# A change to a kernel

A Trainium2 kernel in raw Bass. Each change is traced through the code before it is run; then its result is given, and at the end why.

## The inputs

From the reference program:

~~~python
kernel_name = 'mk_perceiver_d1_seqx_r2_6412f3'
~~~

The reference program's inputs, by name, type and shape:

~~~text
x: float32 [1, 512, 1024]
ctx_512: float32 [1, 8192, 256]
L0_xattn_Wq: float32 [1024, 1024]
L0_xattn_Wkv_expand: float32 [2048, 256]
L0_xattn_Wout: float32 [1024, 1024]
L0_attn_w_gate: float32 [5632, 1024]
L0_attn_norm_gate: float32 [1024]
L0_attn_w_down: float32 [1024, 2816]
L0_attn_norm_down: float32 [2816]
L0_ffn_rms_weight: float32 [1024]
L0_ffn_router_w: float32 [1024, 8]
L0_ffn_w_gate: float32 [8, 1024, 512]
L0_ffn_w_up: float32 [8, 1024, 512]
L0_ffn_w_down: float32 [8, 512, 1024]
L0_ffn_sw_gate: float32 [1024, 512]
L0_ffn_sw_up: float32 [1024, 512]
L0_ffn_sw_down: float32 [512, 1024]
~~~

## The kernel

This version passes the check below. Parts that the changes do not touch are left out, as marked.

~~~python
from contextlib import ExitStack
import concourse.bass as bass
from concourse import mybir
P = 128
TOK, DM, LAT = 512, 1024, 256
NT = TOK // P
KD = DM // P
KL = LAT // P
NH, HD = 16, 64
NPAIR = NH // 2
FB, KB = 2816, 22
GC, GW = 11, 256
NE, FE, KE = 8, 512, 4
# ... lines 14 to 16 left out
NS = 3
R = 160
TAIL_R = R - P
MAXT = NS + NE + (2 * TOK - 1) // R
XT_TILES = MAXT + 2
HEAD = ((0, 0), (0, 1), (0, 2), (1, 0), (1, 1), (1, 2), (0, 3), (1, 3))
BLK0 = NS - 1
GATHER = (XT_TILES - BLK0) * R
DRAM_TILES = MAXT + NT + 2
NZERO = (XT_TILES - NS) * R // (P // 2)
TB = (0, 1)
# ... lines 28 to 34 stand in the diff
YB = ((6, 0), (1, 2), (4, 5), (3, 7))
ZB = (0, 1, 4, 3)
WQA = 6
WARM = 20
HGRP = ((0, 8), (8, 16), (16, 22))
WO_ORDER = (0, 1, 3, 2)
M_FIRST = (2, 3, 4, 5, 0, 1)
LAST = ((8, 0), (8, 1), (9, 0), (9, 1), (10, 0), (10, 1), (8, 2), (8, 3), (9, 2), (9, 3), (10, 2), (10, 3))
DORD = (0, 2, 1, 3, 4, 5, 6, 7, 8, 9, 10)
RORD = (0, 2, 1, 3, 4, 5, 6, 7, 8, 9, 10)
HTB = ((2, 3, 2), (2, 3, 2), (2, 3, 4), (5, 4, 2))
# ... lines 46 to 58 left out
def program(nc, x, ctxT, wv, wqk, wo, wbit, n_gate, n_down, n_rms, wrt, wmoe, out, rows_dram):
    es = ExitStack()
    with es:
# ... lines 62 to 148 left out
        last = Region(a.at)
        ZERO = last("ZERO", [P, DM // 2], f32)
# ... lines 151 to 165 left out
        TD2 = b("TD2", [P, KB - 16, DM], bf16)
        HQT = [b(f"HQT{s}", [P, KB, P], bf16) for s in range(2)]
# ... lines 168 to 180 left out
        WH, WL = [None] * 3, [None] * 3
        WH[1:] = [c(f"WH{m}", [P, RAW * 2], f32r) for m in (1, 2)]
        HTH = c("HTH", [P, KE, P], f32r)
        HTL = c("HTL", [P, KE, P], f32r)
        SI = c("SI", [P, FE], f32)
        XT = nc.alloc_sbuf_tensor_at("XT", [P, KD, TAIL_R], f32, offset=HTH.manual_sbuf_range[0] + 4 * KE * 2 * R)
        assert c.at == HB.manual_sbuf_range[0]
        WH[0] = c("WH0", [P, RAW * 2], f32r)
        WL[0] = c("WL0", [P, RAW * 2], f32r)
        EX = c("EX", [P, KD, 2, R], f32r)
# ... lines 191 to 196 left out
        WL[1:] = [c(f"WL{m}", [P, RAW * 2], f32r) for m in (1, 2)]
# ... lines 198 to 202 left out
        HE = Region(a.at)("HE", [P, FE], f32)
# ... lines 204 to 219 left out
        H3T = [r(f"H3T{t}", [P, KD, P], f32) for t in range(2)]
        H3T += [nc.alloc_sbuf_tensor_at(f"H3T{t}", [P, KD, P], f32, offset=T.manual_sbuf_range[0])
# ... lines 222 to 228 left out
        bank = [BK[i // 3][:, i % 3 * 512:i % 3 * 512 + 512] if i < 6 else BK[i - 4][:, :] for i in range(8)]
        S = {}
        def s(name):
            if name not in S:
                S[name] = sem(name)
            return S[name]
        for n in ("const", "v_eps", "sqrt", "ln",
                  "x_in0", "x_in1", "x_in2", "x_in3", "ctx_in", "ctx_in2", "norm_in",
                  "xn", "xn_a", "wq_pe", "xt_pe", "xt_hi", "xt_lo", "ct_hi", "ct_lo", "wv_hi", "wv_lo", "v_pe", "v_ev", "wv_in",
                  "wq_hi", "wq_a", "q_pe", "k_pe", "q_hi", "q_lo", "k_hi", "k_lo", "vp_hi", "vp_lo", "s_pe",
                  "nmax", "exp", "rsum", "pn", "t_pe", "pt_hi", "pt_lo", "av_pe", "ot_hi", "ot_lo",
# ... lines 240 to 246 stand in the diff
            s(n)
        in_a = [sem(f"raw_a{j}") for j in range(5)]
        free_a = [sem(f"free_a{j}") for j in range(5)]
        in_x = [sem(f"raw_x{j}") for j in range(2)]
        sum_x = [sem(f"sum_x{j}") for j in range(2)]
        in_b = [sem(f"raw_b{j}") for j in range(4)]
        in_c = [sem(f"raw_c{j}") for j in range(6)]
        free_c = [sem(f"free_c{j}") for j in range(6)]
        blk = es.enter_context(nc.Block())
        def r3(ap, n):
            return ap.rearrange("p (a b) -> p a b", a=n)
        def three(e, dst, pairs, first, last):
            m, n = None, len(pairs)
            for i, (sh, sl, mh, ml) in enumerate(pairs):
                for j, (st, mv) in enumerate(((sh, mh), (sh, ml), (sl, mh))):
                    m = e.matmul(dst, st, mv, start=first and i == 0 and j == 0, stop=last and i == n - 1 and j == 2)
            return m
        def highs(e, dst, pairs, first=True):
            for i, (sh, mh, ml) in enumerate(pairs):
                e.matmul(dst, sh, mh, start=first and i == 0, stop=False)
# ... lines 267 to 290 left out
        def group_of(e, gi):
            e_n = CNT[0:1, bass.ds(gi, 1)] if not isinstance(gi, int) else CNT[0:1, gi:gi + 1]
            e_t = CNT[0:1, bass.ds(gi + 10, 1)] if not isinstance(gi, int) else CNT[0:1, gi + 10:gi + 11]
            return e.value_load(e_n, min_val=1, max_val=NT), e.value_load(e_t, min_val=NS, max_val=MAXT - 1)
        def waits(e, *pairs):
            at = [(s(n) if isinstance(n, str) else n, v if isinstance(v, int) else e.snap(v)) for n, v in pairs]
            for sm, v in at:
                e.wait_ge(sm, v)
# ... lines 299 to 334 left out
        def _(e):
# ... lines 336 to 425 left out
            def group_loads(gi, first):
                for j in (1, 2, 3, 0, 4, 5) if first else range(6):
                    if first and j < 4:
                        e.wait_ge(s("ternd"), DORD.index((10, 5, 6, 7)[j]) + 1)
                    elif first:
                        e.wait_ge(s("d_pe"), 2 * NT)
                    else:
                        e.wait_ge(free_c[j], gi)
                    e.dma_start(RC[j][:, :], wmoe[bass.ds(gi * 6 + j, 1), :, :].rearrange("a p n -> p (a n)"))\
# ... lines 435 to 438 left out
            e.wait_ge(s("cnt"), 1)
            e.wait_ge(s("zero"), 16 * NZERO)
            e.wait_ge(s("h3"), NT)
            total = e.value_load(CNT[0:1, 31:32], min_val=NS + NE, max_val=MAXT)
            row = e.snap((total - BLK0) * R)
            e.dma_start(rows_dram[bass.ds(row, P), :], H3[:, NS, :]).then_inc(s("x_in3"), 16)
# ... lines 445 to 452 left out
            e.wait_ge(s("et_lo"), 3 * NS + 1)
            e.dma_start(XY[XTAIL, :], rows_dram[2 * R + P:3 * R, :]).then_inc(s("e_in"), 16)
            def store(t):
                row, tail = e.snap((t - NS) * R), e.snap((t - NS) * R + P)
                waits(e, ("ys_a", t + 1), ("ys_d", t + 1), ("y_st", t * 32 + 32))
                e.dma_start(rows_dram[bass.ds(row, P), :], YS[:, :]).then_inc(s("y_st"), 16)
                e.dma_start(rows_dram[bass.ds(tail, TAIL_R), :], XY[YTAIL, :]).then_inc(s("y_st"), 16)
            def tile(t):
                row, tail = e.snap((t - NS + 3) * R), e.snap((t - NS + 3) * R + P)
                store(t)
                e.wait_ge(s("et_pe"), t * 2 + 4)
                e.dma_start(XG[:, :], rows_dram[bass.ds(row, P), :]).then_inc(s("e_in"), 16)
                e.dma_start(XY[XTAIL, :], rows_dram[bass.ds(tail, TAIL_R), :]).then_inc(s("e_in"), 16)
            with e.Fori(1, NE) as gi:
                group_loads(gi + 1, False)
                n, t0 = group_of(e, gi)
                with e.Fori(0, n) as i:
                    tile(t0 + i)
            for j in range(6):
                e.wait_ge(free_c[j], NE + 1)
# ... lines 473 to 477 left out
            waits(e, ("y_st", total * 32 + 64), ("e_in", total * 32 + 64))
# ... lines 479 to 488 left out
        def _(e):
# ... lines 490 to 505 left out
            def zero_rows(half):
                src = rows_dram[bass.ds(half * (P // 2) + R * (NS - BLK0), P // 2), :]
                e.dma_start(src.rearrange("a (u v) -> (a u) v", u=2), ZERO[:, :]).then_inc(s("zero"), 16)
# ... lines 509 to 542 left out
            def wo_lo(m):
                e.wait_ge(s("wo_hi"), WO_ORDER.index(m) + 1)
                e.tensor_tensor(WOL[m][:, :, :], r3(RA[WO_SLOTS[m]][:, :], 2), WOH[m][:, :, :].bitcast(f32),
# ... lines 546 to 560 left out
            own["pool"] = Own(e, "pself")
            def newton(n):
# ... lines 563 to 566 left out
                for step in range(3):
# ... lines 568 to 571 left out
                    if step < 2:
# ... lines 573 to 586 left out
            e.wait_ge(s("slots"), 1)
            e.wait_ge(s("h3"), NT)
            e.wait_ge(s("zero"), 16 * NZERO)
            for k in range(2):
                for t in range(NT):
                    e.indirect_dma_start(rows_dram[0:GATHER, :], bass.IndirectOffsetOnAxis(ap=SLOT[:, k, t:t + 1], axis=0),
                                         H3[:, t, :], None).then_inc(s("scat"), 16)
            e.wait_ge(s("scat"), 16 * 2 * NT)
            e.sem_inc(s("rows"), 1)
            with e.Fori(2, NE + 1) as gi:
                waits(e, ("m_hi", gi * 6 + 6))
                at = slice(RAW, 2 * RAW)
                e.tensor_tensor(WL[2][:, at], RC[5][:, :], WH[2][:, at].bitcast(f32), ALU.subtract).then_inc(free_c[5], 1)
            for j in range(4):
                e.wait_ge(free_c[j], NE + 2)
# ... lines 602 to 608 left out
        def _(e):
# ... lines 610 to 627 left out
            def rows_t_lo(t):
                for q in range(2):
                    n = 2 * t + q
                    e.wait_ge(s("xt_hi"), n + 1)
                    e.tensor_tensor(XTL[:, 4 * q:4 * q + 4, t * P:t * P + P], r3(bank[2 + n % 4], 4),
# ... lines 633 to 694 left out
            def wo_lo(m):
                e.wait_ge(s("wo_hi"), WO_ORDER.index(m) + 1)
                e.tensor_tensor(WOL[m][:, :, :], r3(RA[WO_SLOTS[m]][:, :], 2), WOH[m][:, :, :].bitcast(f32),
# ... lines 698 to 783 left out
            def block_stats(u, t, n, at, width):
                waits(e, ("h", n + 9))
                e.bn_stats(BH[:, t, bass.ds(u, 1), :].rearrange("p a b -> p (a b)"), HB[:, t, bass.ds(at, width)])\
                    .then_inc(s("hst"), 1)
            def unit_max(u, at, width, t0=0, t1=NT):
                waits(e, ("hnd", u * 4 + t1))
# ... lines 790 to 868 left out
            def hidden_integers(t, k0=0, k1=KB):
# ... lines 870 to 874 left out
            def second_residual(t):
# ... lines 876 to 880 left out
                ins.then_inc(s("x3"), 1)
            def split(gi, m, qs=(0, 1)):
                for q in qs:
                    j = 2 * m + q
                    e.wait_ge(s("m_hi"), gi * 6 + (M_FIRST[j] if isinstance(gi, int) and gi == 1 else j) + 1)
                    e.tensor_tensor(WL[m][:, q * RAW:q * RAW + RAW], RC[j][:, :],
                                    WH[m][:, q * RAW:q * RAW + RAW].bitcast(f32), ALU.subtract)\
                        .then_inc(free_c[j], 1)
            def rows_lo(t):
                for q in range(2):
                    e.wait_ge(s("et_hi"), t * 3 + q + 1)
                    e.tensor_tensor(EX[:, 4 * q:4 * q + 4, 1, 0:P], r3(bank[4 + q], 4),
                                    EX[:, 4 * q:4 * q + 4, 0, 0:P].bitcast(f32), ALU.subtract).then_inc(s("et_lo"), 1 + q)
            def tail_rows(t, to=XT):
                waits(e, ("e_in", t * 32 + 32))
                for j in range(4):
                    at = slice(TAIL_R * j, TAIL_R * j + TAIL_R)
                    ins = e.transpose(to[at, :, :], r3(XY[XTAIL, :], KD)[:, :, at])
                ins.then_inc(s("et_lo"), 1)
            def first_rows_lo():
                e.wait_ge(s("et_hi"), NS * 3 + 1)
                e.tensor_tensor(EX[:, :, 1, P:R], XT0[:, :, :], EX[:, :, 0, P:R].bitcast(f32), ALU.subtract)
                for q in range(2):
                    ks = slice(4 * q, 4 * q + 4)
                    e.wait_ge(s("x_in1"), 17 + q)
                    e.tensor_tensor(EX[:, ks, 1, 0:P], r3(bank[TB_FIRST[q]], 4), XH0[:, ks, :].bitcast(f32),
                                    ALU.subtract).then_inc(s("et_lo"), 1)
            def routed_lo(t, at=TB):
                for q in range(2):
                    ks = slice(4 * q, 4 * q + 4)
                    e.wait_ge(s("et_hi"), t * 3 + q + 1)
                    ins = e.tensor_tensor(EX[:, ks, 1, 0:P], r3(bank[at[q]], 4), EX[:, ks, 0, 0:P].bitcast(f32), ALU.subtract)
                    if q == 0:
                        ins.then_inc(s("et_lo"), 1)
                e.wait_ge(s("et_hi"), t * 3 + 3)
                e.tensor_tensor(EX[:, :, 1, P:R], XT[:, :, :], EX[:, :, 0, P:R].bitcast(f32), ALU.subtract)\
                    .then_inc(s("et_lo"), 1)
            def gate_sum(t, q):
                waits(e, ("gate_a", t * 3 + q + 1))
                v = SR[:, 2 * q:2 * q + 2, :]
                e.tensor_tensor(v, routed_columns(2 * q, 2, 0), v, ALU.add).then_inc(s("hsum"), 1)
            def routed_product(t):
                waits(e, ("gate_a", t * 3 + 3))
                for n, (f, m) in enumerate(((0, 2), (2, 1), (3, 1))):
                    waits(e, ("up_pe", t * 4 + f + m))
# ... lines 926 to 928 left out
                    waits(e, ("hsum", t * 5 + n + 3))
# ... lines 930 to 934 left out
            def routed_hidden_lo(t, q):
                ks = slice(2 * q, 2 * q + 2)
                e.wait_ge(s("ht_hi"), t * 2 + q + 1)
                e.tensor_tensor(HX[:, ks, R:R + TAIL_R], SR[:, ks, P:R], HX[:, ks, P:R].bitcast(f32), ALU.subtract)
                e.tensor_tensor(HX[:, ks, R + TAIL_R:2 * R], SR[:, ks, 0:P], HX[:, ks, 0:P].bitcast(f32), ALU.subtract)\
                    .then_inc(s("ht_lo"), 1)
            def hidden_product(t):
                waits(e, ("gate_a", t * 3 + 3), ("up_pe", t * 4 + 4))
# ... lines 943 to 945 left out
                if isinstance(t, int) and t == 0:
                    e.wait_ge(s("pos_pe"), 1)
                    e.tensor_copy(POS[:, :], bank[7][:, 64:104]).then_inc(s("pos_rd"), 1)
            def hidden_lo(t, hi=HTH, lo=HTL):
                for q in range(2):
                    e.wait_ge(s("ht_hi"), t * 2 + q + 1)
                    e.tensor_tensor(lo[:, 2 * q:2 * q + 2, :], r3(bank[6 + q][:, 0:256], 2),
# ... lines 953 to 956 left out
            def shared_tile(t):
                hidden(t)
                rows_lo(t + 1)
            def shared_result(t, n, at=2):
                waits(e, ("y2_pe", n + 2))
                for q in range(2):
                    v = XRES[:, t, q * 512:q * 512 + 512]
                    ins = e.tensor_tensor(v, bank[at + q], v, ALU.add)
                ins.then_inc(s("ys_d"), 1)
            def result(t):
                waits(e, ("y2_pe", t + 1), ("y_st", t * 32 + 32))
                e.tensor_copy(YS[:, 512:1024], bank[AB[1]])
                waits(e, ("ys_a", t + 1))
                for q in range(2):
# ... lines 971 to 979 stand in the diff
                e.sem_inc(s("v_eps"), 1)
                veps[0] += 1
                o(e.scalar_tensor_tensor(out=H3[:, t, :], in0=XRES[:, t, :], scalar=col(1)[:, one], in1=NR[:, :],
                                         op0=ALU.add, op1=ALU.mult))
                inv_sqrt(e, col(2)[:, one], col(3)[:, one], col(5)[:, one], veps[0])
                e.sem_inc(s("ln"), 1)
            for n in range(6):
                last_block(n)
                last_stats(n)
                if n == 2:
# ... lines 990 to 1003 left out
            for ks in HGRP:
                hidden_integers(1, *ks)
# ... lines 1006 to 1017 left out
            down_clamp(9)
            last_maximum(4, 2, 8 * GW, 3 * GW, 27)
            down_clamp(10)
            hidden_scale(2, 8, 5)
            for ks in HGRP:
                hidden_integers(2, *ks)
            down_scale(0)
            second_residual(0)
            down_scale(2)
            hidden_integers(3)
            e.wait_ge(s("x3"), 1)
# ... lines 1029 to 1047 stand in the diff
            e.wait_ge(s("lg_pe"), NT)
            e.wait_ge(s("zero"), 16 * NZERO)
            e.tensor_copy(HE[0:8, :], bank[7][0:8, :]).then_inc(s("lgs"), 1)
            split(0, 2, (1,))
            e.wait_ge(s("lgt_pe"), 1)
            o(e.tensor_copy(LG[:, :, :], bank[7][:, 0:32].rearrange("p (a b) -> p a b", a=NT)))
            for t in range(NT):
                ins = e.max(M8[:, t, :], LG[:, t, :])
            o(ins)
            for t in range(NT):
                ins = e.max_index(I8[:, t, :], M8[:, t, :], LG[:, t, :])
            o(ins)
            o(e.tensor_copy(I8F[:, :, :], I8[:, :, :]))
            e.tensor_tensor(E1[:, :, :], M8[:, :, 1:2], M8[:, :, 0:1], ALU.subtract).then_inc(s("top"), 1)
# ... lines 1062 to 1067 left out
            e.wait_ge(s("pos_rd"), 1)
# ... lines 1069 to 1080 left out
            e.tensor_copy(CNT[:, :], CTF[0:1, :]).then_inc(s("cnt"), 1)
# ... lines 1082 to 1089 left out
            e.tensor_scalar(SLOT[:, :, :].rearrange("p a b -> p (a b)"), SLF[:, :], float(-BLK0 * R), None, ALU.add)\
                .then_inc(s("slots"), 1)
            e.sem_inc(s("ys_d"), NS - 1)
            e.wait_ge(s("e1"), 1)
# ... lines 1094 to 1097 left out
            rows_lo(2)
            shared_result(0, NS - 1)
            split(1, 2)
            tail_rows(NS, XT0)
            split(1, 0, (0,))
            first_rows_lo()
            hidden_product(NS - 1)
            split(1, 0, (1,))
# ... lines 1106 to 1108 left out
            split(1, 1)
# ... lines 1110 to 1118 left out
            def split_most(gi):
                for m in range(3):
                    split(gi, m, (0, 1) if m < 2 else (0,))
            e.wait_ge(s("cnt"), 1)
            with e.Fori(1, NE) as gi:
                n, t0 = group_of(e, gi)
                with e.Fori(0, n) as i:
                    tile(t0 + i)
                split_most(gi + 1)
# ... lines 1128 to 1131 left out
            split(NE + 1, 0)
            result(total)
            split(NE + 1, 1)
            split(NE + 1, 2)
# ... lines 1136 to 1147 left out
            waits(e, ("ys_d", total + 2))
            routed(1)
            routed(2, "ys_d")
            waits(e, ("ys_d", total + 3), ("y2_pe", total + 3))
# ... lines 1152 to 1157 left out
            waits(e, ("y2_pe", total + 4))
# ... lines 1159 to 1164 left out
        def _(e):
            e.preload_act_table(ACT.Sqrt)
            def context_hi(m):
                e.wait_ge(s(("ctx_in", "ctx_in2")[m]), 16)
                e.activation(CTH[:, m, :], CTX[:, m, :], ACT.Copy).then_inc(s("ct_hi"), 1)
            def value_weights(m, q):
                e.wait_ge((s("wv_in"), in_a[0])[m], 16)
                cs = slice(q * 512, q * 512 + 512)
                e.activation(WVH[:, m, cs], RA[0][:, m * DM + q * 512:m * DM + q * 512 + 512], ACT.Copy)\
# ... lines 1174 to 1180 left out
            def v_evac(n):
                q, t = 1 - n // NT, n % NT
                e.wait_ge(s("v_pe"), n + 1)
                e.activation(V[:, t, q * 512:q * 512 + 512], bank[VB[q][t]], ACT.Copy).then_inc(s("v_ev"), 1)
# ... lines 1185 to 1188 left out
            def xt_evac(t):
                for q in range(2):
                    n = 2 * t + q
                    e.wait_ge(s("xt_pe"), n + 1)
                    e.activation(XTH[:, 4 * q:4 * q + 4, t * P:t * P + P], r3(bank[2 + n % 4], 4), ACT.Copy)\
# ... lines 1194 to 1197 left out
            for q, at in enumerate((slice(0, WQA * P), slice(WQA * P, STRIP))):
                if q == 0:
                    e.wait_ge(in_x[1], 16)
                e.activation(WQH[:, :, :].rearrange("p a b -> p (a b)")[:, at], RX[1][:, at], ACT.Copy)\
# ... lines 1202 to 1212 left out
            def absum_kept(j, chunk, n, last):
                if last:
                    e.wait_ge(*last)
# ... lines 1216 to 1218 left out
            def k_split(c):
                e.wait_ge(s("k_pe"), c + 1)
                e.activation(KH[:, :], bank[7], ACT.Copy).then_inc(s("k_hi"), 1)
            def q_split(c):
                e.wait_ge(s("q_pe"), c + 1)
                e.activation(QH[:, :], bank[6], ACT.Copy, scale=HD ** -0.5).then_inc(s("q_hi"), 1)
            def values_hi(c):
                e.activation(VH[:, :, 0:3:2, :], V[:, :, bass.ds(c * P, P)].rearrange("p t (a b) -> p t a b", a=2),
                             ACT.Copy).then_inc(s("vp_hi"), 1)
# ... lines 1228 to 1235 left out
            def probs_hi(c):
                for h in range(2):
                    e.wait_ge(s("t_pe"), c * 2 + h + 1)
                    e.activation(PTH[h][:, :], STR[h][:, 0:STRIP], ACT.Copy).then_inc(s("pt_hi"), 1)
            def out_hi(c):
                e.wait_ge(s("av_pe"), c + 1)
                e.activation(OTH[:, bass.ds(c, 1), :].rearrange("p a n -> p (a n)"), bank[7], ACT.Copy)\
# ... lines 1243 to 1254 left out
            def wo_hi(m):
                j = WO_SLOTS[m]
                e.wait_ge(in_a[j], 16 * WO_IN[m])
                e.activation(WOH[m][:, :, :], r3(RA[j][:, :], 2), ACT.Copy).then_inc(s("wo_hi"), 1)
# ... lines 1259 to 1290 left out
            def rows_out(t):
                e.wait_ge(s("zt_pe"), t + 1)
                e.activation(XQ[:, :, t * P:t * P + P], r3(bank[ZB[t]].bitcast(bf16), 8), ACT.Copy)\
                    .then_inc(s("xq"), 1)
            def rounded(j, use):
                if not isinstance(use, int) or use:
                    e.wait_ge(in_b[j], use * 16)
                e.activation(RB16[j], RB[j][:, :], ACT.Copy, scale=SW[:, 0:1]).then_inc(s("rnd"), 1)
            def rounded_down(i):
# ... lines 1300 to 1304 left out
                e.activation(raw[:, :].bitcast(i16)[:, 0:RAW], raw[:, :], ACT.Copy, scale=SW[:, 1:2])\
# ... lines 1306 to 1333 left out
            def head_block(n):
# ... lines 1335 to 1337 left out
                elif n == 0:
# ... lines 1339 to 1349 left out
            def gate_block(c, t):
                n = 4 * c + t
                waits(e, ("g_pe", n + 2), ("h", n + 5))
# ... lines 1353 to 1370 left out
            def last_block(n):
                c, t = LAST[n]
                waits(e, ("g_pe", 32 + n + 2), ("h", 8 + 32 + n - 4 + 1))
# ... lines 1374 to 1379 left out
            def hidden_t(t, qs=(0, 1, 2)):
                for q in qs:
                    k0, k1 = HGRP[q]
                    e.wait_ge(s("ht_pe"), 3 * t + q + 1)
                    e.activation(HQT[(t + 1) % 2][:, k0:k1, :], r3(bank[HTB[t][q]].bitcast(bf16)[:, 0:P * (k1 - k0)], k1 - k0),
                                 ACT.Copy).then_inc(s("hqt"), 1)
            def split(gi, t0, ms=(0, 1, 2), qs=(0, 1)):
                for m in ms:
                    if t0 is not None:
                        e.wait_ge(s(("gate_pe", "up_pe", "y2_pe")[m]), t0 + 1 if m == 2 else t0 * (2, 4)[m])
                    for q in qs:
                        e.wait_ge(in_c[2 * m + q], gi * 16 + 16)
                        e.activation(WH[m][:, q * RAW:q * RAW + RAW], RC[2 * m + q][:, :], ACT.Copy)\
                            .then_inc(s("m_hi"), 1)
            def router_root(t):
                root(e, col(2)[:, t:t + 1], col(3)[:, t:t + 1])
            def router_scale(t):
                e.wait_ge(s("ln"), t + 2)
                e.activation(H3[:, t, :], H3[:, t, :], ACT.Copy, scale=col(5)[:, t:t + 1]).then_inc(s("h3"), 1)
            def router_rows(t):
# ... lines 1400 to 1407 stand in the diff
            hidden_t(0, (2,))
            e.wait_ge(s("ternd"), DORD.index(3) + 1)
            hidden_t(1)
            rounded_down(8)
            rounded_down(9)
            rounded_down(10)
            hidden_t(2)
# ... lines 1415 to 1423 stand in the diff
                    e.activation(EX[:, 4 * q:4 * q + 4, 0, 0:P], r3(bank[4 + q], 4), ACT.Copy).then_inc(s("et_hi"), 1 + q)
            def first_rows_hi():
                e.wait_ge(s("et_lo"), NS * 3 + 1)
                e.activation(EX[:, :, 0, P:R], XT0[:, :, :], ACT.Copy).then_inc(s("et_hi"), 1)
                for q in range(2):
                    e.wait_ge(s("et_pe"), NS * 2 + q + 1)
                    e.activation(XH0[:, 4 * q:4 * q + 4, :], r3(bank[TB_FIRST[q]], 4), ACT.Copy).then_inc(s("x_in1"), 1)
                e.wait_ge(s("up_pe"), NS * 4)
                for q in range(2):
                    e.wait_ge(s("et_lo"), NS * 3 + 2 + q)
                    e.activation(EX[:, 4 * q:4 * q + 4, 0, 0:P], r3(bank[TB_FIRST[q]], 4), ACT.Copy).then_inc(s("et_hi"), 1)
            def routed_hi(t, at=TB):
                for q in range(2):
                    e.wait_ge(s("et_pe"), t * 2 + q + 1)
# ... lines 1438 to 1456 stand in the diff
                for q in range(2):
                    ins = e.activation(XY[YTAIL, q * 512:q * 512 + 512], bank[6 + q][XTAIL, :], ACT.Copy)
                ins.then_inc(s("ys_a"), 1)
            def hidden(t, n, hi=HTH):
                e.wait_ge(s("gate_pe"), t * 2 + 2)
                e.activation(SI[:, :], bank[0], ACT.Silu).then_inc(s("gate_a"), 3)
                if n == NS - 1:
                    split(1, NS, (0,))
                    first_rows_hi()
                for q in range(2):
                    e.wait_ge(s("ht2_pe"), n * 2 + q + 1)
                    e.activation(hi[:, 2 * q:2 * q + 2, :], r3(bank[6 + q][:, 0:256], 2), ACT.Copy)\
                        .then_inc(s("ht_hi"), 1)
                if n < NS - 1:
                    rows_hi(t + 1)
            def tile(t):
                result(t)
                for q in range(2):
                    waits(e, ("gate_pe", t * 2 + q + 1))
                    e.activation(SR[:, 2 * q:2 * q + 2, :], routed_columns(2 * q, 2, 1), ACT.Copy)\
                        .then_inc(s("gate_a"), 1)
                for q in range(2):
                    ks = slice(2 * q, 2 * q + 2)
                    waits(e, ("hsum", t * 5 + q + 1))
                    ins = e.activation(SR[:, ks, :], SR[:, ks, :], ACT.Silu)
                ins.then_inc(s("gate_a"), 1)
                for q in range(2):
                    ks = slice(2 * q, 2 * q + 2)
                    e.wait_ge(s("eh"), t * 2 + q + 1)
                    e.activation(HX[:, ks, 0:R], SR[:, ks, :], ACT.Copy).then_inc(s("ht_hi"), 1)
                routed_hi(t + 1)
            hidden(0, 0)
            e.wait_ge(s("top"), 1)
            e.activation(WT[:, 1, :], E1[:, :, :].rearrange("p a b -> p (a b)"), ACT.Exp).then_inc(s("e1"), 1)
            hidden(1, 1, HT1H)
            split(1, NS, (2,))
# ... lines 1493 to 1495 left out
            split(1, NS, (1,))
            e.wait_ge(s("ys_d"), NS)
            e.wait_ge(s("ht_lo"), 2 * NS)
            e.wait_ge(s("cnt"), 1)
            with e.Fori(1, NE) as gi:
                n, t0 = group_of(e, gi)
                with e.Fori(0, n) as i:
                    tile(t0 + i)
                split(gi + 1, t0 + n)
# ... lines 1505 to 1508 left out
            split(NE + 1, total, (0,))
            split(NE + 1, total, (1,), (0,))
            result(total)
            split(NE + 1, total, (1,), (1,))
            split(NE + 1, total, (2,))
            hidden(total, NS)
        @blk.tensor
        def _(e):
# ... lines 1517 to 1553 left out
            def part(ks, hi, lo, at):
                return [(WQH[:, at + k, :], WQL[:, at + k, :], hi[:, k, :], lo[:, k, :]) for k in ks]
# ... lines 1556 to 1569 left out
            def scores(c):
                for h in range(2):
                    for col, n, first in MBLK:
                        e.matmul(STR[h][:, col:col + n], IDB[:, :], MASK[:, 0:n], start=first, stop=False,
# ... lines 1574 to 1595 left out
            def attend(c, more):
# ... lines 1597 to 1599 left out
                for n, (V1, P1, h) in enumerate(((VH, PTH, 0), (VL, PTH, 0), (VH, PTH, 1), (VL, PTH, 1),
# ... lines 1601 to 1603 left out
                    elif n > 3:
# ... lines 1605 to 1622 left out
            def wout(t, q, ks, first, last):
                cs = slice(q * 512, q * 512 + 512)
                return three(e, bank[YB[t][q]],
                             [(OTH[:, k, t * P:t * P + P], OTL[:, k, t * P:t * P + P],
                               WOH[k // 2][:, k % 2, cs], WOL[k // 2][:, k % 2, cs]) for k in ks], first, last)
# ... lines 1628 to 1697 left out
            def down_part(t, q, k0, k1):
                for k in range(k0, k1):
                    m = e.matmul(bank[DB[t][q]], HQT[(t + 1) % 2][:, k, :],
                                 (TD1[:, k, :] if k < 16 else TD2[:, k - 16, :])[:, q * 512:q * 512 + 512],
                                 start=k == 0, stop=k == KB - 1)
                if k1 == KB:
                    m.then_inc(s("d_pe"), 1)
# ... lines 1705 to 1710 left out
            down_part(0, 0, 0, 6)
            hidden_t(0, (2,))
            down_ready(3)
            down_part(0, 0, 6, 8)
            down_part(0, 1, 0, 8)
            hidden_t(1)
            for q in range(2):
                e.wait_ge(s("h"), 8 + 32 + LAST.index((9, 2 + q)) + 1)
                down_part(1, q, 0, 8)
            for k0, i in ((8, 5), (12, 7)):
                down_ready(i)
                for q in range(2):
                    down_part(0, q, k0, k0 + 4)
            e.wait_ge(s("hqt"), 5)
            for q in range(2):
                down_part(1, q, 8, 16)
            down_ready(9)
            for q in range(2):
                down_part(0, q, 16, 20)
            down_ready(10)
            for q in range(2):
                down_part(0, q, 20, KB)
            down_part(1, 0, 16, KB)
            hidden_t(2, (0,))
            down_part(1, 1, 16, KB)
            e.wait_ge(s("h"), 8 + 44)
            hidden_t(2, (1, 2))
            e.wait_ge(s("x3"), 1)
            for g, ks in enumerate(HGRP):
                e.wait_ge(s("hqt"), 7 + g)
                down_part(2, 0, *ks)
# ... lines 1742 to 1765 stand in the diff
                m.then_inc(s("lg_pe"), 1)
            def logits_t():
                e.wait_ge(s("lgs"), 1)
                for t in range(NT):
                    m = e.transpose(bank[7][:, 8 * t:8 * t + 8], HE[0:8, t * P:t * P + P], IDF[0:8, 0:8])
                m.then_inc(s("lgt_pe"), 1)
            def ranks():
                e.wait_ge(s("slots_m"), 1)
                for t in range(NT):
                    for u in range(t + 1):
                        e.matmul(bank[7][:, 64 + 8 * t:72 + 8 * t], (TRI if u == t else ONEB)[:, :], MSB[:, u, :],
                                 start=u == 0, stop=u == t)
                for t in range(NT):
                    m = e.matmul(bank[7][:, 96:104], ONEB[:, :], MSB[:, t, :], start=t == 0, stop=t == NT - 1)
                m.then_inc(s("pos_pe"), 1)
            def rows_t(q, rows, at=(4, 5)):
                for k in range(4):
                    cs = slice((4 * q + k) * P, (4 * q + k + 1) * P)
                    m = e.transpose(bank[at[q]][:, k * P:k * P + P], rows[:, cs], IDF[:, :])
                m.then_inc(s("et_pe"), 1)
            def routed_rows(t, at=TB):
# ... lines 1787 to 1804 stand in the diff
                    if k == 4:
                        e.wait_ge(free_c[3], 1)
                    e.matmul(bank[1], EX[:, k, 1, 0:P], WH[1][:, k * FE:k * FE + FE], start=k == 0, stop=False)
                e.wait_ge(s("ys_d"), NS)
                routed_rows(NS, TB_FIRST)
                e.wait_ge(s("cnt"), 1)
                tiles_first.append(e.value_load(CNT[0:1, 1:2], min_val=1, max_val=NT))
                for k in range(KD):
                    e.matmul(bank[1], EX[:, k, 0, 0:P], WH[1][:, k * FE:k * FE + FE], start=False, stop=False)
                    m = e.matmul(bank[1], EX[:, k, 0, 0:P], WL[1][:, k * FE:k * FE + FE], start=False, stop=k == KD - 1)
# ... lines 1815 to 1824 stand in the diff
                    for q in range(2):
                        if m or q:
# ... lines 1827 to 1839 stand in the diff
                    waits(e, ("ys_a", t + 1), ("ys_d", t + 1), (free_c[4], gi + 1), (free_c[5], gi + 1))
                    kept_result(HT1H, HT1L, 2)
                if n == 0:
                    ranks()
                for h in range(2):
                    e.wait_ge(s("eh"), t * 2 + h + 1)
                    if h == 1 and n == 0:
                        e.wait_ge(s("pos_rd"), 1)
                    for k in (2 * h, 2 * h + 1):
                        m = e.transpose(bank[6 + h][:, k % 2 * P:k % 2 * P + P], HE[:, k * P:k * P + P], IDF[:, :])
# ... lines 1850 to 1852 left out
                elif n < NS - 1:
                    rows_t(1, H3[:, n + 1, :])
                    if n == 0:
                        waits(e, ("ht_hi", 2), (free_c[4], 1), (free_c[5], 1))
                    first_result(n)
            def tails(h, rows=None):
# ... lines 1859 to 1863 left out
                for q in range(2):
                    for k in (2 * h, 2 * h + 1):
                        n = 4 * q + 2 * (k % 2)
                        if k:
                            e.matmul(bank[6 + q][XTAIL, :], HX[:, k, P:R], WL[2][:, down_at(k, q)], start=False, stop=False)
                            row_block(n)
                        mm = e.matmul(bank[6 + q][0:2 * TAIL_R, :], HX[:, k, P:R + TAIL_R], WH[2][:, down_at(k, q)],
                                      start=k == 0, stop=k == KE - 1)
                        row_block(n if k == 0 else n + 1)
                        if k == 0:
                            e.matmul(bank[6 + q][XTAIL, :], HX[:, k, P:R], WL[2][:, down_at(k, q)], start=False, stop=False)
                            row_block(n + 1)
                return mm
            def gate_halves():
                for f in range(2):
                    for k in range(KD):
                        at = slice(k * FE + f * P, k * FE + f * P + P)
                        e.matmul(bank[GBK[f]][:, 0:2 * R], WH[0][:, at], EX[:, k, :, :].rearrange("p a b -> p (a b)"),
                                 start=k == 0, stop=False)
                for f in range(2):
                    for k in range(4):
                        at = slice(k * FE + f * P, k * FE + f * P + P)
                        e.matmul(bank[GBK[f]][:, 0:R], WL[0][:, at], EX[:, k, 0, :], start=False, stop=False)
            def gate_rest():
                for f in range(2):
                    for k in range(4, KD):
                        at = slice(k * FE + f * P, k * FE + f * P + P)
                        mm = e.matmul(bank[GBK[f]][:, 0:R], WL[0][:, at], EX[:, k, 0, :], start=False, stop=k == KD - 1)
                mm.then_inc(s("gate_pe"), 1)
            def routed_tile(t, gi):
                waits(e, ("et_lo", t * 3 + 3), (free_c[0], gi + 1), ("m_hi", gi * 6 + 2))
                gate_halves()
                waits(e, (free_c[1], gi + 1))
                gate_rest()
                for m in range(2):
                    if m:
                        waits(e, (free_c[2], gi + 1), (free_c[3], gi + 1))
                    for f in range(2 - 2 * m, KE):
                        if m and f % 2 == 0:
                            waits(e, ("hsum", t * 5 + f // 2 + 1))
                        for k in range(KD):
                            at = slice(k * FE + f * P, k * FE + f * P + P)
                            if k == KD - 1:
                                e.matmul(bank[GBK[f]][:, 0:R], WL[m][:, at], EX[:, k, 0, :], start=False, stop=False)
                            mm = e.matmul(bank[GBK[f]][:, 0:2 * R], WH[m][:, at],
                                          EX[:, k, :, :].rearrange("p a b -> p (a b)"), start=k == 0, stop=k == KD - 1)
                            if k < KD - 1:
                                e.matmul(bank[GBK[f]][:, 0:R], WL[m][:, at], EX[:, k, 0, :], start=False, stop=False)
                        if m:
                            mm.then_inc(s("up_pe"), 1)
                        elif f % 2:
                            mm.then_inc(s("gate_pe"), 1)
                waits(e, ("hsum", t * 5 + 3), ("ht_lo", t * 2 + 1), ("ys_a", t + 1), ("ys_d", t + 1), (free_c[4], gi + 1),
                      ("e_in", t * 32 + 64))
                tails(0, XG)
                for q in range(2):
                    highs(e, bank[AB[q]], [(HX[:, k, 0:P], WH[2][:, down_at(k, q)], WL[2][:, down_at(k, q)]) for k in (0, 1)])
                waits(e, ("ht_hi", t * 2 + 2), (free_c[5], gi + 1))
                for q in range(2):
                    highs(e, bank[AB[q]], [(HX[:, k, 0:P], WH[2][:, down_at(k, q)], WL[2][:, down_at(k, q)]) for k in (2, 3)],
                          False)
                e.wait_ge(s("ht_lo"), t * 2 + 2)
                for q in range(2):
                    lows(e, bank[AB[q]], [(HX[:, k, R + TAIL_R:2 * R], WH[2][:, down_at(k, q)]) for k in range(KE)])
# ... lines 1928 to 1939 left out
            def y_high(h, q, hi=HTH):
                return [(hi[:, k, :], WH[2][:, down_at(k, q)], WL[2][:, down_at(k, q)]) for k in (2 * h, 2 * h + 1)]
            def y_low(q, lo=HTL):
                return [(lo[:, k, :], WH[2][:, down_at(k, q)]) for k in range(KE)]
# ... lines 1944 to 1946 left out
                        highs(e, bank[to + q], y_high(h, q, hi), h == 0)
                    m = lows(e, bank[to + q], y_low(q, lo))
                m.then_inc(s("y2_pe"), 1)
            def last_result(t):
                kept_result(HTKH, HTKL, 4)
                waits(e, ("ys_d", t + 2), ("ht_hi", t * 2 + 2))
                for q in range(2):
                    for h in range(2):
                        highs(e, bank[2 + q], y_high(h, q), h == 0)
                    if q == 0:
# ... lines 1957 to 1964 stand in the diff
            e.wait_ge(s("et_hi"), NS * 3 + 3)
            e.wait_ge(s("m_hi"), 10)
            with e.Fori(0, tiles_first[0]) as i:
                routed_tile(i + NS, 1)
            with e.Fori(2, NE) as gi:
                n, t0 = group_of(e, gi)
                with e.Fori(0, n) as i:
                    routed_tile(t0 + i, gi)
            n, t0 = group_of(e, NE)
            with e.Fori(0, n) as i:
# ... lines 1975 to 2022 left out
~~~

## The check

Each version is built for the chip and then run in the instruction-level simulator with its race detector on. The run must end, and the outputs must be finite and agree with the reference within bounds. A version can fail by a data race, a semaphore race, a deadlock, NaN or inf, wrong values, a read of memory that it has not written, or a refusal by the build. The simulator fills memory that was never written with NaN and refuses most reads of bytes that still belong to an earlier tile.

## Change 1, to the kernel above

~~~diff
--- before.py
+++ after.py
@@ -28,7 +28,7 @@
 TB_FIRST = (2, 5)
 GBK = (0, 1, 3, 4)
 AB = (2, 5)
-HB3 = ((4, 5), (6, 1), (2, 3), (6, 1))
+HB3 = ((4, 5), (6, 1), (4, 5), (6, 1))
 VB = ((6, 7, 0, 1), (2, 3, 4, 5))
 WO_SLOTS = (4, 3, 0, 2)
 WO_IN = (6, 8, 9, 8)
@@ -240,7 +240,7 @@
                   "nd_in", "nr_in", "gscale", "raw_d", "raw_8", "rnd_d", "ternd", "hst", "hmx", "wo_hi", "wo_d", "wo_p", "x2",
                   "y_tile", "hnd", "wsum", "wsum_pe", "wscale", "zq", "zt_pe", "xq",
                   "rnd", "tern_a", "tern", "g_pe", "silu", "h", "hq", "ht_pe", "hqt", "d_pe", "x3", "sh_last",
-                  "h3", "h3t_pe", "h3t_a", "h3t_d", "lg_pe", "lgs", "lgt_pe", "pos_rd", "top", "e1", "pos_pe", "cnt", "slots", "scat", "pself", "zero",
+                  "h3", "h3t_pe", "h3t_a", "lg_pe", "lgs", "lgt_pe", "pos_rd", "top", "e1", "pos_pe", "cnt", "slots", "scat", "pself", "zero",
                   "dself",
                   "slots_m", "rows", "y_all", "m_hi", "e_in", "et_pe", "et_hi", "et_lo", "gate_pe", "up_pe", "gate_a", "hsum", "eh", "ht2_pe",
                   "ht_hi", "ht_lo", "y2_pe", "ys_a", "ys_d", "y_st", "fin_in0", "fin_in1", "fin_in2", "fin_in3", "fin_b0", "fin_b1", "fin_b2", "fin_b3", "fin", "out"):
@@ -971,9 +971,6 @@
                     v = XY[YTAIL, q * 512:q * 512 + 512]
                     ins = e.tensor_tensor(v, bank[6 + q][YTAIL, :], v, ALU.add)
                 ins.then_inc(s("ys_d"), 1)
-            def router_evac(t):
-                e.wait_ge(s("h3t_pe"), 2 * t)
-                e.tensor_copy(H3T[t][:, 4:8, :], r3(bank[HB3[t][1]], 4)).then_inc(s("h3t_d"), 1)
             def router_rows(t):
                 one = slice(t, t + 1)
                 tile_stats(e, t, 1e-6)
@@ -1029,19 +1026,16 @@
             e.wait_ge(s("nr_in"), 16)
             router_rows(0)
             for t in range(1, NT):
-                if t == NT - 1:
+                if t == NT - 2:
+                    rows_lo(0)
+                elif t == NT - 1:
                     split(0, 0, (0,))
                 second_residual(t)
-                if t == NT - 1:
-                    split(0, 0, (1,))
                 e.wait_ge(s("x3"), t + 1)
                 router_rows(t)
-            rows_lo(0)
-            router_evac(1)
-            router_evac(2)
+            split(0, 0, (1,))
             e.wait_ge(s("lg_pe"), 1)
             split(0, 1, (0,))
-            router_evac(3)
             e.wait_ge(s("lg_pe"), 2)
             split(0, 1, (1,))
             split(0, 2, (0,))
@@ -1400,8 +1394,10 @@
                 router_root(t)
                 router_scale(t)
             def router_evac(t):
-                e.wait_ge(s("h3t_pe"), 2 * t - 1)
-                e.activation(H3T[t][:, 0:4, :], r3(bank[HB3[t][0]], 4), ACT.Copy).then_inc(s("h3t_a"), 1)
+                for q in range(2):
+                    if t:
+                        e.wait_ge(s("h3t_pe"), 2 * t + q - 1)
+                    e.activation(H3T[t][:, 4 * q:4 * q + 4, :], r3(bank[HB3[t][q]], 4), ACT.Copy).then_inc(s("h3t_a"), 1)
             e.wait_ge(s("rnd_d"), RORD.index(3) + 1)
             hidden_t(0, (0, 1))
             rounded_down(7)
@@ -1415,9 +1411,6 @@
             router_root(0)
             hidden_t(3)
             router_scale(0)
-            router_rows(1)
-            split(0, None, (0,))
-            router_rows(2)
             def rows_hi(t):
                 for q in range(2):
                     e.wait_ge(s("et_pe"), t * 2 + q + 1)
@@ -1438,19 +1431,23 @@
                     e.activation(EX[:, 4 * q:4 * q + 4, 0, 0:P], r3(bank[at[q]], 4), ACT.Copy).then_inc(s("et_hi"), 1)
                 e.wait_ge(s("et_lo"), t * 3 + 1)
                 e.activation(EX[:, :, 0, P:R], XT[:, :, :], ACT.Copy).then_inc(s("et_hi"), 1)
+            router_root(1)
+            rows_hi(0)
+            router_scale(1)
+            router_evac(0)
+            split(0, None, (0,))
+            router_root(2)
+            router_evac(1)
+            router_scale(2)
             e.wait_ge(s("d_pe"), 2 * NT)
             split(0, None, (1,), (0,))
-            rows_hi(0)
-            for q in range(2):
-                e.activation(H3T[0][:, 4 * q:4 * q + 4, :], r3(bank[HB3[0][q]], 4), ACT.Copy).then_inc(s("h3t_a"), 1)
+            router_evac(2)
+            split(0, None, (1,), (1,))
             router_root(3)
-            router_evac(1)
-            split(0, None, (1,), (1,))
+            split(0, None, (2,), (0,))
             router_scale(3)
-            router_evac(2)
-            split(0, None, (2,), (0,))
+            split(0, None, (2,), (1,))
             router_evac(3)
-            split(0, None, (2,), (1,))
             def result(t):
                 waits(e, ("y2_pe", t + 1), ("y_st", t * 32 + 32), ("et_lo", t * 3 + 3))
                 e.activation(YS[:, 0:512], bank[AB[0]], ACT.Copy)
@@ -1742,24 +1739,22 @@
             hidden_t(3)
             down_part(2, 1, 0, KB)
             e.wait_ge(s("hqt"), 12)
-            for q in range(2):
-                down_part(3, q, 0, KB)
             def router_t(t):
                 e.wait_ge(s("h3"), t + 1)
-                if t in (1, 2):
-                    e.wait_ge(s("x3"), t + 2)
+                if t == 1:
+                    e.wait_ge(s("x3"), 3)
+                elif t == 2:
+                    e.wait_ge(s("et_lo"), 3)
+                    e.wait_ge(s("h3t_a"), 2)
                 elif t == 3:
-                    e.wait_ge(s("h3t_a"), 3)
-                    e.wait_ge(s("h3t_d"), 1)
+                    e.wait_ge(s("h3t_a"), 4)
                 for q in range(2):
                     for k in range(4):
                         m = e.transpose(bank[HB3[t][q]][:, k * P:k * P + P],
                                         H3[:, t, (4 * q + k) * P:(4 * q + k + 1) * P], IDF[:, :])
                     m.then_inc(s("h3t_pe" if t else "et_pe"), 1)
             def logits(t):
-                e.wait_ge(s("h3t_a"), t + 2)
-                if t:
-                    e.wait_ge(s("h3t_d"), t)
+                e.wait_ge(s("h3t_a"), 2 * t + 2)
                 for k in range(KD):
                     m = e.matmul(bank[7][0:8, t * P:t * P + P], WR[:, k, :], H3T[t][:, k, :],
                                  start=k == 0, stop=k == KD - 1)
@@ -1787,18 +1782,39 @@
                 waits(e, ("e_in", t * 32 + 32))
                 for q in range(2):
                     rows_t(q, XG, at)
-            def routing(step):
-                if step == (0, 0):
-                    logits(0)
-                elif step == (0, 1):
-                    logits(1)
-                    router_t(3)
-                elif step == (0, 2):
-                    logits(2)
-                    logits(3)
-                elif step == (1, 0):
-                    logits_t()
             tiles_first = []
+            def high_weights(m, row, ks, first, last):
+                for k in ks:
+                    ins = e.matmul(bank[m], EX[:, k, row, 0:P], WH[m][:, k * FE:k * FE + FE],
+                                   start=first and k == ks[0], stop=last and k == ks[-1])
+                return ins
+            def low_weights(m, ks, last):
+                for k in ks:
+                    ins = e.matmul(bank[m], EX[:, k, 0, 0:P], WL[m][:, k * FE:k * FE + FE],
+                                   start=False, stop=last and k == ks[-1])
+                return ins
+            def first_products():
+                e.wait_ge(s("et_hi"), 3)
+                e.wait_ge(s("et_lo"), 3)
+                e.wait_ge(s("m_hi"), 2)
+                high_weights(0, 1, range(KD), True, False)
+                high_weights(0, 0, range(KD), False, False)
+                for t in range(NT - 1):
+                    logits(t)
+                router_t(NT - 1)
+                for q in range(2):
+                    e.wait_ge(free_c[q], 1)
+                    ins = low_weights(0, range(4 * q, 4 * q + 4), q == 1)
+                ins.then_inc(s("gate_pe"), 2)
+                logits(NT - 1)
+                e.wait_ge(s("m_hi"), 4)
+                high_weights(1, 1, range(KD), True, False)
+                logits_t()
+                high_weights(1, 0, range(KD), False, False)
+                for q in range(2):
+                    e.wait_ge(free_c[2 + q], 1)
+                    ins = low_weights(1, range(4 * q, 4 * q + 4), q == 1)
+                ins.then_inc(s("up_pe"), 4)
             def last_up():
                 e.wait_ge(free_c[2], 1)
                 for k in range(KD):
@@ -1815,10 +1831,13 @@
                 m.then_inc(s("up_pe"), 4)
             def tile(t, n, gi):
                 more = n < NS
-                waits(e, ("et_hi", t * 3 + 3), (free_c[0], gi + 1))
+                if n == 0:
+                    first_products()
+                else:
+                    waits(e, ("et_hi", t * 3 + 3), (free_c[0], gi + 1))
                 if not more:
                     waits(e, ("et_lo", t * 3 + 3))
-                for m in range(2):
+                for m in range(2 if n else 0):
                     if m and n == NS - 1:
                         last_up()
                         continue
@@ -1827,13 +1846,9 @@
                             waits(e, (free_c[2 * m + q], gi + 1))
                         highs(e, bank[m], [(EX[:, k, 0, 0:P], WH[m][:, k * FE:k * FE + FE], WL[m][:, k * FE:k * FE + FE])
                                            for k in range(4 * q, 4 * q + 4)], q == 0)
-                        if n == 0:
-                            routing((m, q))
                     e.wait_ge(s("et_lo"), t * 3 + 3)
                     lows(e, bank[m], [(EX[:, k, 1, 0:P], WH[m][:, k * FE:k * FE + FE]) for k in range(KD)])\
                         .then_inc(s(("gate_pe", "up_pe")[m]), (2, 4)[m])
-                    if n == 0:
-                        routing((m, 2))
                 if n < NS - 1:
                     rows_t(0, H3[:, n + 1, :])
                 elif not more:
@@ -1957,8 +1972,11 @@
                         waits(e, ("ht_lo", t * 2 + 2))
                     m = lows(e, bank[2 + q], y_low(q))
                     m.then_inc(s(("y2_pe", "sh_last")[q]), 1)
-            for t in range(NT - 1):
-                router_t(t)
+            router_t(0)
+            down_part(3, 0, 0, KB)
+            router_t(1)
+            down_part(3, 1, 0, KB)
+            router_t(2)
             e.sem_inc(s("y2_pe"), NS)
             for t in range(NS):
                 tile(t, t, 0)
~~~

### Trace

1. The hunks in order.
- H1: `HB3[2]` goes from banks (2,3) to (4,5), the banks of tile 0.
- H2: semaphore `h3t_d` is dropped.
- H3, H4 (VectorE): `router_evac` is removed. `rows_lo(0)` moves into the loop at t=2, before `second_residual(2)`. `split(0,0,(1,))` moves after the loop.
- H5 to H7 (ScalarE): `router_evac` copies both halves, two `h3t_a` increments per tile. `rows_hi(0)`, roots, scales, evacuations and splits are reordered.
- H8 (TensorE): `down_part(3,·)` moves. `router_t` and `logits` get new waits.
- H9 to H11: `routing` is replaced by `first_products` (banks 0, 1, 6, 7, EX, WH, WL).
- H12: the order becomes `router_t(0)`, `down_part(3,0)`, `router_t(1)`, `down_part(3,1)`, `router_t(2)`.

2. Counts. `h3t_a` after evac 0..3 is 2, 4, 6, 8. `logits(t)` waits 2t+2 = 2, 4, 6, 8, which matches. `h3t_pe`: `router_t` 1..3 gives 1..6, and evac waits `2*t+q-1` = 1,2 / 3,4 / 5,6. `m_hi` order on ScalarE: m0q0=1, m0q1=2, m1q0=3, m1q1=4, m2q0=5, m2q1=6. VectorE `split` with gi=0 waits j+1, the same numbers. `first_products` adds `gate_pe` 2 and `up_pe` 4, as the skipped loop did. No remaining printed line names `h3t_d`.

3. Does the new order close a cycle?
- ScalarE `rows_hi(0)` waits `et_pe` 1, 2 from `router_t(0)`, which needs `h3` 1 from `router_scale(0)`, earlier on ScalarE.
- VectorE `rows_lo(0)` waits `et_hi` 1, 2 (`t*3+q+1`). These come from `rows_hi(0)`, which sits after `router_root(1)`, fed by VectorE `router_rows(1)` at t=1.
- `router_t(1)` waits `h3` 2 and `x3` 3. `second_residual(2)` follows `rows_lo(0)`, and tile 2's down matmuls are issued before `router_t(0)`.
- `router_t(2)` waits `h3` 3. `router_scale(2)` follows `router_evac(1)`, which needs only `router_t(1)`.
- `d_pe` 8 comes from `down_part(3,1)`, issued before `router_t(2)`.
- `router_t(3)` needs `router_scale(3)`, behind `router_root(3)` and the splits, which wait on DMA semaphores. VectorE `router_rows(3)` lies behind `split(0,0,(0,))` (`m_hi` 1) and `x3` 4, none of which needs `first_products`.
- `low_weights(0, 4..7)` waits `free_c[1]`, from `split(0,0,(1,))` directly after the loop.
- VectorE's `lg_pe` 1 and 2 come from `logits(0)` and `logits(1)`, before any `free_c` wait. `free_c[2]` and `free_c[3]` follow them. `logits_t` needs `lgs`, which follows `lg_pe` 4 and `split(0,2,(0,))` (`m_hi` 5).
The chain has no cycle in the printed lines.

4. Banks 4, 5, first writer. `router_t(0)` now precedes `down_part(3,·)`. `HTB[3]` = (5,4,2) was read by ScalarE `hidden_t(3)`. TensorE passes `e.wait_ge(s("hqt"), 12)` before `router_t(0)`, so those reads are complete. `DB` is defined in left-out lines. The waits name the banks indirectly: the old `router_t` waited `x3` 3 before banks (6,1) and `x3` 4 before banks (2,3), which suggests that DB[2] shares a bank with (6,1) and that DB[3] ⊂ (2,3). That is not proven. On that reading `down_part(3,·)` does not touch 4, 5, and the removed `x3` 4 wait is no longer needed once tile 2 leaves banks (2,3).

5. Banks 4, 5, readers and rewrite. `rows_hi(0)` reads bank 4, then bank 5, with `et_hi` reaching 1 and then 3. `rows_lo(0)` at q=0 waits `et_hi` 1 and reads bank 4. At q=1 it waits 2, which is met only by the jump to 3, and reads bank 5. `router_t(2)` overwrites after `et_lo` 3 and `h3t_a` 2, covering `rows_lo(0)` and `router_evac(0)`. `rows_hi(0)` is covered through `et_lo`. The rewrite is ordered.

6. Two engines reading banks 4 and 5. ScalarE `router_evac(0)` reads `bank[HB3[0][q]]` = 4, 5 with no wait (`if t:`). Does anything order it against VectorE `rows_lo(0)`, which reads `bank[4 + q]` on all 128 partitions?
- Between `rows_hi(0)` and `router_evac(0)` ScalarE runs only `router_scale(1)`, with `e.wait_ge(s("ln"), t + 2)` = 3.
- `router_scale(0)` waits 2, so `router_rows(0)` gives 2 and `router_rows(1)` gives 3. That increment is issued at t=1, before `rows_lo(0)` at t=2.
- `rows_lo(0)` waits only `et_hi`, not `h3t_a`.
So the two reads are unordered. The Trainium skill, "PSUM — Partial Sum Buffer", states that two engines on one bank × quadrant raise `PSUM_COLLISION`, and that a ScalarE read with a VectorE read counts.
The old code has the same pair: `rows_hi(0)`, then at once the ScalarE copies of banks 4, 5 into `H3T[0]`, while VectorE ran `rows_lo(0)` waiting only on `et_hi`. Did the old code order it? Old `rows_hi(0)` came after `router_rows(2)` and the `d_pe` 8 wait, and old `rows_lo(0)` came after the loop. No wait joined them there either. That version ends clean under the same race detector, which is evidence that a read against a read is not reported. The chip hazard remains, and the step stays a residual risk.

7. Banks 6, 1. `router_t(1)` keeps `x3` 3. Evac 1 reads after `h3t_pe` 1, 2. `router_t(3)` rewrites after `h3t_a` 4. Evac 3 reads bank 1 and raises `h3t_a` to 8. `high_weights(1,1,…)` starts bank 1 after `logits(3)`, which waits for 8, so the write follows the read.

8. Bank 0 and accumulation. `high_weights(0,1,…,True,False)` sets start on k=0 only. `logits` writes bank 7 and `router_t(3)` writes banks 6, 1, so no start clears bank 0 mid-group. `logits_t` writes bank 7 inside bank 1's group. The terms are lo·WH, hi·WH, hi·WL, equal to `highs` plus `lows`. `WL[m]` for k 0..3 spans 4·FE = 2048 columns and k 4..7 the next 2048. Eight k of 512 fill `RAW*2`, so RAW = 2048 and the halves match `free_c[q]`. The earlier VectorE readers of bank 0 are the residuals. The old first write to bank 0 followed `router_t(2)`'s `x3` 4. The new one has only `x3` 3 behind it: `h3` 3 and `et_lo` 3 do not reach `second_residual(3)`. If DB[3] contained bank 0, this would race. The `x3` 4 wait tied to (2,3) points away from that, but `DB` is not printed.

9. EX written earlier. `rows_hi(0)` no longer follows `d_pe` 8. Does EX alias something `down_part(3,·)` reads (`HQT[0]`, TD1, TD2)? `assert c.at == HB.manual_sbuf_range[0]` places WH0, WL0 and EX from HB's start, over HB. The old `split(0,None,(0,))` already wrote WH0 without a `d_pe` wait. `hidden_integers(3)` and `hidden_t(3)` precede `router_scale(0)`. `WH[1]` lies before HB and keeps its `d_pe` wait. The size of HB and of what follows it is left out, so EX's far end cannot be placed.

10. H3T written earlier. `H3T[0]` and `H3T[1]` (region `r`) are now written before ScalarE's `d_pe` 8 wait. Evac 0 can overlap both `down_part(3,·)` calls, and evac 1 can overlap `down_part(3,1)`. In the old code both came after `d_pe` 8. Region `r`'s base is in left-out lines, so an alias with TD or HQT cannot be tested. `H3T[2]` and `H3T[3]`, placed over other tensors, stay after the `d_pe` wait. Readers are covered by `h3t_a`.

11. Weighing. Counts match, no cycle appears, and every PSUM rewrite in the printed lines has a wait. The riskiest new access is `router_t(2)` overwriting banks 4, 5, closed by `et_lo` 3 and `h3t_a` 2. What stays open is the read-read pair of step 6 and the unseen placements in steps 8 to 10, any of which would surface as a data race. None is shown by a printed line, so a pass is expected.

Verdict before the run: it passes the check (chance of passing: 66 in 100).

### Result

The version failed with a data race.

~~~text
PsumBankConflict: PSUM bank conflict (core 0): DVE READ(BK3) and the earlier Activation READ(BK3) both use PSUM bank 4, partitions 0-31, and nothing orders them: the earlier instruction is Activation instruction #273 and engine DVE is only synchronized with Activation instructions through #270.
Prior Instruction I-2981 : ACT Activation out=[dt.float32@H3T0_172_set:[[1024, 128], [1, 512]]] in=[dt.float32@BK3_set+512:[[1536, 128], [1, 512]], 0, 1, 0] func=ActivationFunctionType.Copy  update:S[h3t_a]++1
Current Instruction I-1786 : DVE TensorTensor wait:S[et_hi]>=1 out=[dt.float32r@EX_148_set+160:[[2560, 128], [320, 4], [1, 128]]] in=[dt.float32@BK3_set+512:[[1536, 128], [1, 512]], dt.float32@EX_148_set:[[2560, 128], [320, 4], [1, 128]]] op=AluOpType.subtract  update:S[et_lo]++1
~~~

## Trying a fix

Step 6 found this pair: Activation #273, the `router_evac(0)` copy of bank 4 into `H3T[0]` that raises `h3t_a`, against the DVE subtract of `rows_lo(0)`, which waits only `et_hi` 1. DVE knows Activation through #270. The repair must order the ScalarE copies after the VectorE reads, per bank, by `et_lo` 1 and 3.

~~~diff
--- before.py
+++ after.py
@@ -1398,4 +1398,6 @@
                     if t:
                         e.wait_ge(s("h3t_pe"), 2 * t + q - 1)
+                    else:
+                        e.wait_ge(s("et_lo"), 2 * q + 1)
                     e.activation(H3T[t][:, 4 * q:4 * q + 4, :], r3(bank[HB3[t][q]], 4), ACT.Copy).then_inc(s("h3t_a"), 1)
             e.wait_ge(s("rnd_d"), RORD.index(3) + 1)
~~~

`rows_lo(0)` raises `et_lo` to 1 after bank 4 and to 3 after bank 5, so each ScalarE copy now follows the VectorE read of its bank. No cycle arises: `rows_lo(0)` needs `rows_hi(0)`, `router_root(1)` and work of tile 1, all earlier on ScalarE, and its increments precede `split(0, 0, (0,))`. The remaining risk is a second fault hidden so far: bank 0 against `DB[3]`, or the far end of `EX`, both resting on left-out lines. Chance of passing: 77 in 100.

The patched version passed the check.

The run confirms that ordering each `router_evac(0)` copy behind the `rows_lo(0)` read of its bank cures the conflict; the patched version was not run on a chip. It gives up only the freedom of the two copies, and of the ScalarE work queued behind them, to run before those reads, and the change stays whole. "must order the ScalarE copies after the VectorE reads" is too strong: `e.wait_ge(s("h3t_a"), 2)` before `rows_lo(0)` gives the opposite order, also without a cycle in the printed lines.

## Why change 1 failed

The rule comes from the Trainium skill, "PSUM — Partial Sum Buffer": two engines may not use one bank × quadrant unordered, reads included. On a chip, overlapping reads raise `PSUM_COLLISION` and mostly return wrong data (not run).

In the original kernel `rows_lo(0)` followed VectorE `router_rows(3)`. Its `inv_sqrt` likely waits on ScalarE's `router_root(3)`, issued after both `H3T[0]` copies; the bodies of `inv_sqrt` and `root` are left out. The change puts `rows_lo(0)` ahead of `router_rows(2)` and `router_rows(3)`, so no such handshake stands between the copies and its reads.

The trace in hindsight. Step 6 found the exact pair and the rule ("So the two reads are unordered"), then discarded it: "No wait joined them there either." That search covered only a wait directly between the two reads. The printed old order suggests an indirect chain, likely through `router_root(3)` and `inv_sqrt`. Step 3 itself treated `router_root` and `router_rows` as coupled but did not carry that to the old code.

The inference "evidence that a read against a read is not reported" was false: the detector reports such a pair. Step 11 should have ranked this pair first, since no wait orders it. Its sentence "None is shown by a printed line" is false for this pair, which step 6 had shown from printed lines alone.

The open points of steps 8 to 10 remain in the patched version, and its run reported none. The recounted semaphore values in steps 2 to 5 hold.

To carry over. When an access to a PSUM bank is moved, list every other engine's access to the same bank × quadrant, reads included, and find the wait chain that orders each pair. If the old code seems to hold the same unordered pair, look for an indirect chain through neighbouring semaphore handshakes that the move has broken.
